# A change to a kernel

A Trainium2 kernel in raw Bass. Each change is traced through the code before it is run; then its result is given, and at the end why.

## The inputs

From the reference program:

~~~python
kernel_name = 'mk_seq_preln_d2_jaxref_r4_d866c9'
~~~

The reference program's inputs, by name, type and shape:

~~~text
L0_attn_x: float32 [16, 512, 256]
L0_attn_w_qkv: float32 [256, 768]
L0_attn_b_qkv: float32 [768]
L0_attn_w_out: float32 [256, 256]
L0_attn_b_out: float32 [256]
L0_ffn_U1: float32 [256, 64]
L0_ffn_V1: float32 [64, 1024]
L0_ffn_b1: float32 [1024]
L0_ffn_U2: float32 [1024, 64]
L0_ffn_V2: float32 [64, 256]
L0_ffn_b2: float32 [256]
L1_attn_Wqkv: float32 [16, 48]
L1_attn_bqkv: float32 [48]
L1_attn_Wr: float32 [256, 256]
L1_attn_br: float32 [256]
L1_ffn_w_up: float32 [1024, 256]
L1_ffn_w_down: float32 [256, 1024]
~~~

## The kernel

This version passes the check below. Parts that the changes do not touch are left out, as marked.

~~~python
from contextlib import ExitStack
import numpy as np
import concourse.bass as bass
from concourse import mybir
F32 = mybir.dt.float32
BF16 = mybir.dt.bfloat16
ALU = mybir.AluOpType
ACT = mybir.ActivationFunctionType
AX_X = mybir.AxisListType.X
P = 128
Q_PARTS = (0, 0, 1, 0, 2, 1)
K_PARTS = (0, 1, 0, 2, 0, 1)
MASK_SCORE = -1.0e9
MASK_DENOM = -1.0e18
# ... lines 15 to 22 stand in the diff
    f[:, F_IDENT:F_IDENT + P] = np.eye(P)
    f[:, F_TRI:F_TRI + P] = i[:, None] >= i[None, :]
    f[:, F_ONES:F_ONES + P] = 1.0
    f[i, F_NORM + i // 16] = -0.5
    for t in range(4):
        f[:, F_COUNT + t] = 512 - (t * P + i)
    b = np.zeros((P, B_COLS), np.float32)
# ... lines 30 to 36 stand in the diff
    def __init__(self, e):
        self.e, self.passed = e, {}
    def wait_ge(self, sem, value):
        name = sem.name
        if value > self.passed.get(name, 0):
            self.e.wait_ge(sem, value)
            self.passed[name] = value
def semaphores(nc, ctx, stage, names):
    return {n: ctx.enter_context(nc.semaphore(f"{stage}_{n}")) for n in names.split()}
class Net:
    def __init__(self, nc, ctx, B, L, D):
        self.nc, self.B, self.L, self.D = nc, B, L, D
        self.T = L // P
# ... lines 50 to 59 left out
        self.ident = self.cf[:, F_IDENT:F_IDENT + P]
        self.ones = self.cf[:, F_ONES:F_ONES + P]
        self.ident_b = self.cb[:, B_IDENT:B_IDENT + P]
    def xb(self, b):
        return self.x[:, b * self.T:(b + 1) * self.T, :]
    def mask(self, at):
        return self.cb[:, at:at + P]
# ... lines 67 to 75 left out
    def pair_stats(self, q, b, pair, stats, stats_sem, aggr_sem):
        use = 2 * b + pair
# ... lines 78 to 86 left out
    for tt in range(2):
# ... lines 88 to 91 left out
H, HD = 16, 16
HALF = 8
GROUP = 4
# ... lines 95 to 99 left out
    for pair in range(2):
# ... lines 101 to 106 left out
UNITS = units_of_group()
N_UNITS = len(UNITS)
PAIR_UNITS = N_UNITS // 2
HALF_UNITS = 2 * N_UNITS
WHERE = {(h, ib): (u, off) for u, segs in enumerate(UNITS) for h, ib, off in segs}
# ... lines 112 to 114 left out
S_BUFS, INV_BUFS, PROB_BUFS = 10, 6, 13
# ... lines 116 to 126 left out
def product(e, net, n, bank, qs, ks, rows, mask, stacks=2):
    g, u = divmod(n, N_UNITS)
    s = (g // 2) % stacks
    for k, (h, ib, off) in enumerate(UNITS[u]):
# ... lines 131 to 137 left out
def attend(e, g, part, o_bank, values_ones, prob, bufs=PROB_BUFS, stacks=2):
    vs, base = (g // 2) % stacks, g * N_UNITS
    for ib in ATTEND[part]:
        for jb in range(ib + 1):
            for h in range(GROUP):
                u, off = WHERE[h, ib]
# ... lines 144 to 148 left out
class AttentionWeights:
    def __init__(self, net, ctx, kind, args):
        self.net, self.kind, self.args = net, kind, args
# ... lines 152 to 155 left out
        self.bias_qk = sb("bias_qk", [P, 4 if ratio else 2])
        self.bias_v = sb("bias_v", [P, D])
# ... lines 158 to 164 left out
    def load(self, q):
# ... lines 166 to 171 left out
        else:
# ... lines 173 to 178 left out
            for h in range(H):
                q.e.dma_start(self.bias_v[:, h * HD:(h + 1) * HD],
                              a["b_in"][2 * HD:3 * HD].partition_broadcast(P)).then_inc(self.sem, 16)
        q.e.dma_start(self.w_o[:, :, :], a["w_o"].rearrange("(c p) n -> p c n", p=P)).then_inc(self.sem, 16)
        q.e.dma_start(self.bias_o[:, :], a["b_o"].partition_broadcast(P)).then_inc(self.sem, 16)
def load_start(net, ctx, x_dram, cf_dram, cb_dram, weights):
    nc = net.nc
    net.x_loaded = [ctx.enter_context(nc.semaphore(f"x{b}_loaded")) for b in range(net.B)]
    s = semaphores(nc, ctx, "start", "const_b const_f")
    with nc.sbuf_tensor("stage_b", [P, B_COLS], F32) as stage, nc.Block() as block:
        @block.sync
        def _(e):
            q = Seq(e)
            row = lambda b: x_dram[b].rearrange("(t p) d -> p t d", p=P)
            e.dma_start(net.xb(0), row(0)).then_inc(net.x_loaded[0], 16)
# ... lines 194 to 196 left out
            e.dma_start(net.xb(1), row(1)).then_inc(net.x_loaded[1], 16)
        @block.vector
        def _(e):
            q = Seq(e)
            e.memset(net.eps_ln[:, :], 1e-5)
            q.wait_ge(s["const_b"], 16)
            q.wait_ge(s["const_f"], 16)
# ... lines 204 to 219 stand in the diff
def ratio_row_at(n, rows):
    for step, at in enumerate(RATIO_ROW):
        b, off = divmod(n - at, 2 * HALF_UNITS)
        if off == 0 and 0 <= b < rows:
            return b, step
    return None, None
def ratio_prep_at(n, halves):
    half, at = divmod(n, HALF_UNITS)
    what = PREP_AT[half % 2].get(at)
    if what in ("x0", "x1"):
        return (half // 2 + 1, 0, what) if half // 2 + 1 < halves // 2 else None
    return (*divmod(half + 1, 2), what) if what and half + 1 < halves else None
def ratio_part_at(n, slots, rows):
    for part, at in enumerate(slots):
        b, off = divmod(n - at, 2 * HALF_UNITS)
        if off == 0 and 0 <= b < rows:
            return b, part
    return None, None
def ratio_post_uses(total):
    order = []
    for n in range(total + 2 * HALF_UNITS):
        g = ratio_group_at(n, total // N_UNITS)
        if g is not None:
            order.append(("group", g))
        b, step = ratio_row_at(n, total // HALF_UNITS // 2)
        if b is not None:
            order.append((("turned", "projected")[step % 2], b, step // 2))
# ... lines 247 to 253 stand in the diff
            order.append(("denoms", n + DENOM_LEAD))
        step = ratio_prep_at(n, halves)
        if step:
            b, m, what = step
            order.append(("prep", ratio_prep(b, what if what[0] == "x" else f"{what}{m}")))
        g = ratio_group_at(n, total // N_UNITS)
        if g is not None:
            order.append(("group", g))
        b, at = ratio_row_at(n, halves // 2)
        if b is not None:
            order.append((("turned", "projected")[at % 2], b, at // 2))
    return order
def ratio_attention(net, w, x_dram):
    nc, B, L, D, T = net.nc, net.B, net.L, net.D, net.T
    halves, total = 2 * B, 2 * B * HALF_UNITS
    post = ratio_post_uses(total)
    uses = ratio_shared_uses(total)
    use_at = {use: i for i, use in enumerate(uses)}
    with ExitStack() as ctx:
# ... lines 273 to 276 left out
        xnT = sb("xn_T", [P, 2, L])
# ... lines 278 to 281 left out
        values_ones = sb("v_ones", [P, 2, T, HALF, 32])
# ... lines 283 to 288 left out
        sq = sb("squares", [P, 2, L])
        n_parts = sb("n_parts", [64, 3, L], BF16)
        inv = sb("inverse", [P, INV_BUFS, L])
        scores = sb("scores", [P, S_BUFS, L])
        dram = lambda n, sh: nc.dram_tensor(f"ratio_{n}", sh, BF16, kind="Internal").ap()
        part_dram = [[dram(f"parts_{c}{i}", [3, HD, HALF, L]) for i in range(2)] for c in "qk"]
        norm_dram = [[dram(f"norms_{c}{i}", [3, HALF, L]) for i in range(2)] for c in "qk"]
        bk = net.banks
# ... lines 297 to 311 stand in the diff
            e = q.e
            def turn_x(b, pair):
# ... lines 314 to 327 stand in the diff
                i.then_inc(s["prep_filled"])
            def norm_rows(half):
                b, m = divmod(half, 2)
# ... lines 331 to 357 stand in the diff
                    q.wait_ge(*gathered(n // HALF_UNITS))
                q.wait_ge(s["maxima"], n - 1)
# ... lines 360 to 392 stand in the diff
                                     w.w_o[:, c, :], start=(c == 0), stop=(c == 1))
                i.then_inc(s["post_filled"])
            def prepare(b, m, what):
                if what[0] == "x":
                    turn_x(b, int(what[1]))
                if what in sides:
# ... lines 399 to 413 stand in the diff
                if n < total:
                    dots(n)
                if 0 <= n - BACK_LAG < total:
                    turn(n - BACK_LAG)
                if n + DENOM_LEAD < total:
                    denoms(n + DENOM_LEAD)
                step = ratio_prep_at(n, halves)
# ... lines 421 to 426 left out
                if b is not None:
                    (project_row if step % 2 else turn_row)(b, step // 2)
# ... lines 429 to 435 stand in the diff
            e = q.e
            def inverse(n):
                q.wait_ge(s["denoms"], n + 1)
                q.wait_ge(s["weighed"], n - INV_BUFS + 1)
                e.activation(inv[:, n % INV_BUFS, :], shared("denoms", n)[:, :], ACT.Ln, scale=-2.0, bias=EPS_RATIO).then_inc(s["log_den"])
                if n % 2:
                    both = inv[:, n % INV_BUFS - 1:n % INV_BUFS + 1, :]
                    q.wait_ge(s["log_den"], n + 1)
                    e.activation(both, both, ACT.Exp, scale=-1.0).then_inc(s["inverse"])
            def exponential(n):
                wd = width(UNITS[n % N_UNITS])
                q.wait_ge(s["turned"], n + 1)
                if n >= PROB_BUFS:
                    q.wait_ge(s["attended"], attended_by(n - PROB_BUFS))
                e.activation(prob[:, n % PROB_BUFS, 0:wd], exp_banks[n % 2][:, 0:wd], ACT.Exp).then_inc(s["prob"])
            def keep_group(g):
                q.wait_ge(s["attended"], 3 * g + 3)
                if g:
                    q.wait_ge(s["post_filled"], post["group", g - 1])
                e.activation(o_group[:, :], o_bank[:, :], ACT.Copy).then_inc(s["o_group"])
            def root(b):
                cols = slice(b * T, (b + 1) * T)
                q.wait_ge(s["bn_aggr"], 2 * b + 2)
                e.activation(net.rstd[:, cols], net.mean_var[:, cols, 1], ACT.Ln, bias=net.eps_ln[:, :]).then_inc(s["log_var"])
                q.wait_ge(s["log_var"], b + 1)
                e.activation(net.rstd[:, cols], net.rstd[:, cols], ACT.Exp, scale=-0.5).then_inc(s["rstd"])
            def keep_x(b, pair):
                q.wait_ge(s["prep_filled"], ratio_prep(b, f"x{pair}"))
                e.activation(xnT[:, :, pair * 256:(pair + 1) * 256],
                             prepared(b, f"x{pair}")[:, :].rearrange("p (c t) -> p c t", c=2), ACT.Copy).then_inc(s["prep_read"])
            def split(half, side):
                b, m = divmod(half, 2)
                bias = w.bias_qk[:, 2 * side + m:2 * side + m + 1]
                q.wait_ge(w.sem, w.loaded)
                q.wait_ge(s["prep_filled"], ratio_prep(b, f"{sides[side]}{m}"))
                q.wait_ge(s[f"parts_{sides[side]}"], 48 * half)
                filled = prepared(b, f"{sides[side]}{m}")
                e.activation(parts[:, side, 0, :], filled[:, :], ACT.Identity, bias=bias).then_inc(s["hi"])
                q.wait_ge(s["prep_filled"], ratio_prep(b - 1, f"n{m}") if b else 0)
                e.activation(sq[:, side, :], filled[:, :], ACT.Square, bias=bias).then_inc(s["squares"])
            def norm(half):
                b, m = divmod(half, 2)
                q.wait_ge(s["prep_filled"], ratio_prep(b, f"n{m}"))
                q.wait_ge(s["norms_q"], 16 * half)
                q.wait_ge(s["norms_k"], 16 * half)
                e.activation(n_parts[:, 0, :], prepared(b, f"n{m}")[0:64, :], ACT.Copy).then_inc(s["norm_hi"])
            def keep_row(b, pair):
                q.wait_ge(s["post_filled"], post["turned", b, pair])
                e.activation(oT[:, :, :], shared("turned", b, pair)[:, :].rearrange("p (c t) -> p c t", c=2), ACT.Copy).then_inc(s["post_read"])
            def prepare(b, m, what):
                if what[0] == "x":
                    keep_x(b, int(what[1]))
                if what in sides:
                    split(2 * b + m, sides.index(what))
                if what == "n":
                    norm(2 * b + m)
            e.preload_act_table_set("natural_log_exp_and_others")
            root(0)
            keep_x(0, 0)
            keep_x(0, 1)
            split(0, 0)
            split(0, 1)
            norm(0)
            for n in range(DENOM_LEAD):
                inverse(n)
            for n in range(total + 2 * HALF_UNITS):
                half, at = divmod(n, HALF_UNITS)
                if 0 <= n - BACK_LAG < total:
                    exponential(n - BACK_LAG)
                if n + DENOM_LEAD < total:
                    inverse(n + DENOM_LEAD)
                step = ratio_prep_at(n, halves)
                if step:
                    prepare(*step)
                if half % 2 == 0 and at == R_ROOT_AT and half // 2 + 1 < B:
                    root(half // 2 + 1)
                b, step = ratio_row_at(n, B)
# ... lines 513 to 517 left out
        def dve(q):
            e = q.e
            def normal(b, pair):
# ... lines 521 to 523 left out
                q.wait_ge(s["prep_filled"], ratio_prep(b, "x0") if pair else ratio_prep(b - 1, "x1") if b else 0)
                for tt in range(2):
                    t = b * T + 2 * pair + tt
                    i = e.tensor_scalar(xn[:, tt, :], net.x[:, t, :], net.mean_var[:, t, 0:1],
                                        net.rstd[:, t:t + 1], ALU.subtract, ALU.mult)
# ... lines 529 to 535 stand in the diff
                q.wait_ge(s["prep_read"], ratio_prep(half // 2, f"{sides[side]}{m}"))
                q.wait_ge(s[f"parts_{sides[side]}"], 48 * half)
                e.tensor_copy(parts[:, side, 1, :], rest[:, :]).then_inc(s["mid"])
            def norm(half):
                q.wait_ge(s["norm_hi"], half + 1)
                q.wait_ge(s["norm_lo"], half)
                e.tensor_tensor(n_rest[:, :], prepared(half // 2, f"n{half % 2}")[0:64, :], n_parts[:, 0, :], ALU.subtract).then_inc(s["prep_read"])
                q.wait_ge(s["prep_read"], ratio_prep(half // 2, f"n{half % 2}"))
# ... lines 544 to 561 stand in the diff
                q.wait_ge(s["inverse"], n // 2 + 1)
                q.wait_ge(s["turned"], n - S_BUFS + 1)
                e.tensor_tensor(scores[:, n % S_BUFS, 0:wd], dot_banks[n % 2][:, 0:wd], inv[:, n % INV_BUFS, 0:wd],
                                ALU.mult).then_inc(s["weighed"])
            def maxima(n):
                pair = n // PAIR_UNITS
                q.wait_ge(s["weighed"], n + 1)
                q.wait_ge(s["lessened"], (pair + 1 - M_BUFS) * PAIR_UNITS)
                for h, ib, off in UNITS[n % N_UNITS]:
                    at, c = slice(off, off + (ib + 1) * P), m_col(h, ib)
                    seg = scores[:, n % S_BUFS, at]
                    i = e.tensor_tensor_reduce(seg, dot_banks[n % 2][:, at], seg, 1.0, 0.0, ALU.mult, ALU.max,
                                               mx[:, pair % M_BUFS, c:c + 1])
                i.then_inc(s["maxima"])
            def finish_group(g):
# ... lines 577 to 579 left out
                q.wait_ge(s["post_filled"], post["group", g])
                if g:
                    q.wait_ge(s["post_read"], post["group", g - 1])
                e.reciprocal(rec[:, :, :], view[:, :, :, HD]).then_inc(s["rec_den"])
                q.wait_ge(s["rec_den"], g + 1)
                if b:
                    q.wait_ge(s["post_filled"], post["turned", b - 1, 1])
                e.tensor_tensor(out, view[:, :, :, 0:HD], rec[:, :, :].unsqueeze(3).to_broadcast([P, T, GROUP, HD]),
                                ALU.mult).then_inc(s["post_read"])
            def add_row(b, pair):
                xs = net.x[:, b * T + 2 * pair:b * T + 2 * pair + 2, :]
                q.wait_ge(s["post_filled"], post["projected", b, pair])
                q.wait_ge(s["x_bias"], T * (b + 1))
                e.tensor_tensor(xs, shared("projected", b, pair)[:, :].rearrange("p (t d) -> p t d", t=2), xs, ALU.add).then_inc(s["post_read"])
            def stats(b, pair):
                q.wait_ge(net.x_loaded[b], 16)
                net.pair_stats(q, b, pair, net.stats_in, s["bn_stats"], s["bn_aggr"])
            def prepare(b, m, what):
                if what in sides:
# ... lines 599 to 606 stand in the diff
            normal(0, 0)
            normal(0, 1)
            e.memset(ones(qs), TWO_ONES).then_inc(s["q_ones"])
# ... lines 610 to 617 stand in the diff
                half, at = divmod(n, HALF_UNITS)
                if n < total:
                    weigh(n)
                    maxima(n)
                step = ratio_prep_at(n, halves)
                if step:
                    prepare(*step)
                if half % 2 == 0 and at in R_XN_AT and half // 2 + 1 < B:
                    normal(half // 2 + 1, R_XN_AT.index(at))
                if half % 2 and at in R_STATS_AT and half // 2 + 2 < B:
                    stats(half // 2 + 2, R_STATS_AT.index(at))
# ... lines 629 to 635 left out
                if b is not None:
                    q.wait_ge(s["post_read"], post["projected", b, pair])
                    net.pair_stats(q, b, pair, net.stats_out, s["out_stats"], s["out_aggr"])
        def pool(q):
            e = q.e
            def split(half, side):
                q.wait_ge(s["mid"], 2 * half + side + 1)
                e.tensor_tensor(parts[:, side, 2, :], rest[:, :], parts[:, side, 1, :], ALU.subtract).then_inc(s["lo"])
# ... lines 644 to 646 left out
            def less(n):
                pair = n // PAIR_UNITS
                q.wait_ge(s["maxima"], n + 1)
                for h, ib, off in UNITS[n % N_UNITS]:
                    w, c = (ib + 1) * P, m_col(h, ib)
# ... lines 652 to 662 stand in the diff
            e.memset(values_ones[:, :, :, :, HD:32], 1.0).then_inc(s["v_ones"])
            split(0, 0)
            split(0, 1)
            norm(0)
# ... lines 667 to 672 stand in the diff
                b, t = ratio_part_at(n, RATIO_BIAS, B)
                if b is not None:
# ... lines 675 to 677 left out
                    e.tensor_tensor(xs, xs, w.bias_o[:, :], ALU.add).then_inc(s["x_bias"])
        def sp(q):
            e = q.e
            def send_parts(half, side):
                q.wait_ge(s["lo"], 2 * half + side + 1)
                q.wait_ge(s["hi"], 2 * half + side + 1)
                if half >= 2:
                    q.wait_ge(*gathered(half - 2))
                for part in range(3):
                    e.dma_start(part_dram[side][half % 2][part].rearrange("d h t -> h d t"),
                                parts[:, side, part, :]).then_inc(s[f"parts_{sides[side]}"], 16)
# ... lines 689 to 712 left out
            first, second, all_heads = slice(0, GROUP), slice(GROUP, HALF), slice(0, HALF)
# ... lines 714 to 734 left out
        with nc.Block() as block:
            @block.sync
            def _(e):
                sp(Seq(e))
            @block.scalar
            def _(e):
                act(Seq(e))
            @block.vector
            def _(e):
                dve(Seq(e))
            @block.gpsimd
            def _(e):
                pool(Seq(e))
            @block.tensor
            def _(e):
                pe(Seq(e))
ZEROED_LAG = 18
FOLD_PROBS = 12
# ... lines 753 to 763 stand in the diff
FOLD_SLOT = 1
def group_at(n, groups):
    g, at = divmod(n - GROUPS_FROM, N_UNITS)
    return g if at == 0 and 0 <= g < groups else None
def row_at(n, rows):
    for step, at in enumerate(ROW_STEPS):
        b, off = divmod(n - at, 2 * HALF_UNITS)
        if off == 0 and 0 <= b < rows:
            return b, step
    return None, None
def bias_at(n, rows):
    for t in range(4):
        b, off = divmod(n - BIAS_FROM - t, 2 * HALF_UNITS)
# ... lines 777 to 779 left out
def out_stats_at(n, rows):
    for pair, at in enumerate(OUT_STATS):
        b, off = divmod(n - at, 2 * HALF_UNITS)
# ... lines 783 to 785 left out
def fold_uses(total):
    order = []
# ... lines 788 to 792 left out
        b, at = row_at(n, total // HALF_UNITS // 2)
# ... lines 794 to 800 left out
def zeroed_prep_uses(B):
    halves = 2 * B
    order = [("x", 0, 0), ("x", 0, 1), ("q", 0), ("k", 0), ("v", 0), ("s", 0)]
    for n in range(halves * HALF_UNITS):
        half, at = divmod(n, HALF_UNITS)
# ... lines 806 to 816 left out
def zeroed_attention(net, w):
    nc, B, L, D, T = net.nc, net.B, net.L, net.D, net.T
    halves, total = 2 * B, 2 * B * HALF_UNITS
    post = fold_uses(total)
    prep = zeroed_prep_uses(B)
    with ExitStack() as ctx:
# ... lines 823 to 826 left out
        xnT = sb("xn_T", [P, 2, L])
# ... lines 828 to 830 left out
        values_ones = sb("v_ones", [P, STACKS, T, HALF, 32])
# ... lines 832 to 852 left out
        sides = "qk"
        gathered = lambda half: (s[f"gathered{half % STACKS}"], 16 * 12 * (half // STACKS + 1))
        folded = lambda pair: (s[f"m_folded{pair % 4}"], 16 * (pair // 4 + 1))
        by_head = lambda a: a.rearrange("p (h d) -> p h d", h=HALF)
        def pe(q):
# ... lines 858 to 866 left out
            def values(half):
                q.wait_ge(s["prep_read"], prep["v", half] - 1)
                for t in range(T):
                    i = e.matmul(prep_bank[:, t * P:(t + 1) * P], xnT[:, half % 2, t * P:(t + 1) * P], w.w_in[:, 2, :],
                                 start=True, stop=True)
                i.then_inc(s["prep_filled"])
            def suffix_sums(half):
                vs = half % STACKS
                blocks = prep_bank[:, :].rearrange("p (t h d) -> p t h d", t=T, h=HALF)
# ... lines 876 to 880 left out
                e.matmul(blocks[:, 2, :, :], net.ones, values_ones[:, vs, T - 1, :, 0:HD], start=False, stop=True,
                         skip_group_check=True).then_inc(s["prep_filled"])
            def dots(n):
# ... lines 884 to 888 left out
            def shift(n):
                g, u = divmod(n, N_UNITS)
                pair, bank, st = n // PAIR_UNITS, exp_banks[n % 2], (g // 2) % STACKS
                q.wait_ge(*folded(pair))
                q.wait_ge(s["prob"], n - 1)
                first = True
                for h, ib, off in UNITS[u]:
                    wd, hh = (ib + 1) * P, (g % 2) * GROUP + h
                    for jb in range(ib + 1):
                        i = e.matmul(bank[:, off + jb * P:off + (jb + 1) * P], ks[0:STACK + FOLD_ROWS, st, hh, jb * P:(jb + 1) * P],
                                     qs[0:STACK + FOLD_ROWS, st, hh, ib * P:(ib + 1) * P], start=first, stop=True, skip_group_check=True)
                        first = False
# ... lines 901 to 961 left out
        def act(q):
# ... lines 963 to 972 left out
            def split(half, side):
                q.wait_ge(w.sem, w.loaded)
                q.wait_ge(s["prep_filled"], prep[sides[side], half])
                q.wait_ge(s[f"parts_{sides[side]}"], 48 * half)
                e.activation(parts[:, side, 0, :], prep_bank[:, :], ACT.Identity, bias=w.bias_qk[:, side:side + 1]).then_inc(s["hi"])
# ... lines 978 to 990 left out
            def exponential(n):
                wd = width(UNITS[n % N_UNITS])
# ... lines 993 to 1061 left out
        def dve(q):
# ... lines 1063 to 1071 left out
            def split(half, side):
                at = 2 * half + side
                q.wait_ge(s["hi"], at + 1)
                q.wait_ge(s["lo"], at)
                e.scalar_tensor_tensor(out=rest[:, :], in0=prep_bank[:, :], scalar=w.bias_qk[:, side:side + 1],
                                       in1=parts[:, side, 0, :], op0=ALU.add, op1=ALU.subtract).then_inc(s["prep_read"])
            def values(half):
                m = half % 2
                bias = by_head(w.bias_v[:, m * P:(m + 1) * P])
                q.wait_ge(w.sem, w.loaded)
                q.wait_ge(s["v_ones"], 1)
                q.wait_ge(s["prep_filled"], prep["v", half])
                q.wait_ge(s["attended"], 3 * 2 * (half - STACKS + 1))
                q.wait_ge(s["prep_filled"], prep["s", half - STACKS] if half >= STACKS else 0)
                e.tensor_tensor(values_ones[:, half % STACKS, :, :, 0:HD], prep_bank[:, :].rearrange("p (t h d) -> p t h d", t=T, h=HALF),
                                bias.unsqueeze(1).to_broadcast([P, T, HALF, HD]), ALU.add).then_inc(s["prep_read"])
            def maxima(n):
                pair, bank = n // PAIR_UNITS, dot_banks[n % 3]
# ... lines 1090 to 1098 left out
            def finish_group(g):
# ... lines 1100 to 1103 left out
                q.wait_ge(s["post_filled"], post["group", g])
                q.wait_ge(s["masked_part"], g + 1)
                q.wait_ge(s["o_tok"], g)
                e.tensor_tensor(rec[:, :, :], view[:, :, :, HD], cnt, ALU.add).then_inc(s["den_sum"])
                e.tensor_tensor(sums, view[:, :, :, 0:HD], sums, ALU.add).then_inc(s["post_read"])
# ... lines 1109 to 1111 left out
                q.wait_ge(s["post_read"], post["group", g])
                if b > 1:
                    q.wait_ge(s["post_filled"], post["turned", b - 2, 1])
                e.tensor_tensor(out, sums, rec[:, :, :].unsqueeze(3).to_broadcast([P, T, GROUP, HD]), ALU.mult).then_inc(s["o_tok"])
            def add_row(b, pair):
                xs = net.x[:, b * T + 2 * pair:b * T + 2 * pair + 2, :]
                q.wait_ge(s["post_filled"], post["projected", b, pair])
                q.wait_ge(s["x_bias"], T * (b + 1))
                e.tensor_tensor(xs, post_bank[:, :].rearrange("p (t d) -> p t d", t=2), xs, ALU.add).then_inc(s["post_read"])
# ... lines 1121 to 1133 stand in the diff
            split(0, 1)
            values(0)
            e.memset(ks[STACK:P, :, :, :].rearrange("p s h t -> p (s h t)").bitcast(F32), TWO_ONES).then_inc(s["k_ones"])
            for n in range(total + 4 * HALF_UNITS):
                half, at = divmod(n, HALF_UNITS)
                pair, i = divmod(n, PAIR_UNITS)
                if n < total:
                    maxima(n)
                if half < halves:
# ... lines 1143 to 1150 left out
                if b is not None:
                    q.wait_ge(s["post_read"], post["projected", b, half_row])
                    net.pair_stats(q, b, half_row, net.stats_out, s["out_stats"], s["out_aggr"])
        def pool(q):
            e = q.e
            def split(half, side):
                q.wait_ge(s["mid"], 2 * half + side + 1)
                e.tensor_tensor(parts[:, side, 2, :], rest[:, :], parts[:, side, 1, :], ALU.subtract).then_inc(s["lo"])
# ... lines 1159 to 1177 left out
            def split_maxima(pair):
                ms = pair % FOLDS
                part = lambda k: m_parts[:, pair % TURNED, 8 * k:8 * k + 8]
                q.wait_ge(s["maxima"], (pair + 1) * PAIR_UNITS)
# ... lines 1182 to 1184 left out
                if pair >= TURNED:
                    q.wait_ge(s["post_filled"], post["maxima", pair - TURNED])
# ... lines 1187 to 1195 left out
            def keep(n):
                units = UNITS[n % N_UNITS]
                to = prob[:, n % FOLD_PROBS, :].rearrange("p (k t) -> p k t", k=T)
                diagonal = to[:, 1::2, :] if len({ib for _, ib, _ in units}) < len(units) else to[:, T - len(units):T, :]
# ... lines 1200 to 1209 stand in the diff
            e.memset(values_ones[:, :, :, :, HD:32], 1.0).then_inc(s["v_ones"])
            q.wait_ge(s["v_ones"], 1)
            e.memset(m_parts[:, :, :], 0.0).then_inc(s["m_zero"])
            split(0, 0)
            split(0, 1)
# ... lines 1215 to 1217 left out
            e.affine_select(drop[:, L - P:L], drop[:, L - P:L], [[-1, P]], ALU.is_gt, low, 0, 1).then_inc(s["dropped"])
            for n in range(total + 4 * HALF_UNITS):
# ... lines 1220 to 1226 left out
                if b is not None:
# ... lines 1228 to 1230 left out
                    e.tensor_tensor(xs, xs, w.bias_o[:, :], ALU.add).then_inc(s["x_bias"])
# ... lines 1232 to 1264 left out
        with nc.Block() as block:
            @block.sync
            def _(e):
                sp(Seq(e))
            @block.scalar
            def _(e):
                act(Seq(e))
            @block.vector
            def _(e):
                dve(Seq(e))
            @block.gpsimd
            def _(e):
                pool(Seq(e))
            @block.tensor
            def _(e):
# ... lines 1280 to 1288 left out
        self.net, self.args = net, args
# ... lines 1290 to 1292 left out
def lowrank_feed_forward(net, args, ternary, zeroed):
    nc, B, L, D, T = net.nc, net.B, net.L, net.D, net.T
    n_slots = B * FC
    PREP_AT, OUT_AT, STATS_AT = {"xa": 2, "xb": 4, "rank": 6}, (3, 5), (4, 7)
    W_FIRST, TURNS = 17, 16
# ... lines 1298 to 1300 left out
    order = [(0, "xa"), (0, "xb"), (0, "rank")]
    for n in range(n_slots):
        b, f = divmod(n, FC)
        for what, at in PREP_AT.items():
# ... lines 1305 to 1311 left out
    prep = {use: i + 1 for i, use in enumerate(order)}
    post = lambda b, pair: 2 * b + pair + 1
    with ExitStack() as ctx:
# ... lines 1315 to 1320 left out
        xnT = sb("lowrank_xn_T", [P, 2, 2, L])
# ... lines 1322 to 1339 left out
        def pe(q):
# ... lines 1341 to 1358 left out
            def quantise(step):
# ... lines 1360 to 1364 left out
                if W_FIRST <= step < W_FIRST + TURNS:
                    k, row, col = turns[step - W_FIRST]
# ... lines 1367 to 1414 left out
        def act(q):
            e = q.e
            e.activation(scale[:, :], net.mean_var[:, :, 1], ACT.Sqrt, bias=net.eps_ln[:, :]).then_inc(s["std"])
            for n in range(n_slots):
# ... lines 1419 to 1422 left out
                e.activation(hidden[:, n % H_BUFS, :], h_banks[n % 4][:, :], ACT.Gelu_apprx_tanh,
                             bias=b1[:, f:f + 1]).then_inc(s["gelu"])
                step = weight_step(n) - W_FIRST
                if 0 <= step < TURNS:
                    k, row, col = turns[step]
# ... lines 1428 to 1430 left out
        def dve(q):
# ... lines 1432 to 1449 left out
                e.tensor_copy(rank_in[:, b % 2, :], prep_bank[:, :]).then_inc(s["prep_read"])
# ... lines 1451 to 1472 left out
                    e.tensor_scalar(w_th[:, k, 1:2], prep_bank[:, 0:1], 1.0 / (F * D), 0.5, ALU.mult, ALU.mult).then_inc(s["prep_read"])
# ... lines 1474 to 1479 left out
            def add(b, pair):
# ... lines 1481 to 1483 left out
                e.tensor_tensor(xs, post_bank[:, :].rearrange("p (t d) -> p t d", t=2), xs, ALU.add).then_inc(s["post_read"])
# ... lines 1485 to 1506 left out
        def pool(q):
            e = q.e
            def bias(b):
# ... lines 1510 to 1547 left out
        with nc.Block() as block:
            @block.sync
            def _(e):
                sp(Seq(e))
            @block.scalar
            def _(e):
                act(Seq(e))
            @block.vector
            def _(e):
                dve(Seq(e))
            @block.gpsimd
            def _(e):
                pool(Seq(e))
            @block.tensor
            def _(e):
# ... lines 1563 to 1566 left out
def ternary_feed_forward(net, ternary, result):
    nc, B, L, D, T = net.nc, net.B, net.L, net.D, net.T
    n_slots = B * FC
    with ExitStack() as ctx:
# ... lines 1571 to 1581 left out
        sq = sb("squares", [P, 2, L])
        total = sb("square_sum", [P, 2, L])
# ... lines 1584 to 1654 left out
            def square(n):
                b, f = divmod(n, FC)
                to = sq[:, n % 2, :]
                if f == 0:
                    q.wait_ge(s["h_rows"], b - 1)
                    to = total[:, b % 2, :]
                else:
                    used = n - 4 if f == 2 else n - 2
                    if used > 0:
                        q.wait_ge(s["h_summed"], summed(used))
                e.activation(to, h_banks[n % H_BANKS][:, :], ACT.Square).then_inc(s["h_squared"])
# ... lines 1666 to 1799 left out
def two_layer_kernel(nc, a, out):
    B, L, D = a["L0_attn_x"].shape
    with ExitStack() as ctx:
        net = Net(nc, ctx, B, L, D)
# ... lines 1804 to 1833 left out
~~~

## The check

Each version is built for the chip and then run in the instruction-level simulator with its race detector on. The run must end, and the outputs must be finite and agree with the reference within bounds. A version can fail by a data race, a semaphore race, a deadlock, NaN or inf, wrong values, a read of memory that it has not written, or a refusal by the build. The simulator fills memory that was never written with NaN and refuses most reads of bytes that still belong to an earlier tile. The race detector takes semaphore waits and drains, with what follows from them, as order. Queue order serves between TensorE's matmuls and transposes, except in the row-tile case below; on another engine it does not order a compute instruction's write after an earlier compute instruction's read, whatever the distance. It also counts as data races, when nothing orders them, two engines on one PSUM bank and 32-partition quadrant, reads included; two matmuls from different row tiles of one tiling mode into one bank and quadrant; and two Pool instructions in which different Q7 cores both read or both write the same 16 partitions, the cores being counted from each operand's start partition. A wait on an engine's compute instruction covers its earlier compute instructions. Most reads of SBUF or PSUM bytes last written under another tensor's name are refused, padding included.

## Change 1, to the kernel above

~~~diff
--- before.py
+++ after.py
@@ -15,8 +15,8 @@
 MASK_DROP = -1.0e30
 F_IDENT, F_TRI, F_ONES, F_NORM, F_COUNT = 0, 128, 256, 384, 416
 F_COLS = 420
-B_IDENT, B_DENOM, B_SCORE, B_MAX1 = 0, 128, 256, 384
-B_COLS = 512
+B_IDENT, B_DENOM, B_MAX1 = 0, 128, 256
+B_COLS = 384
 def constants():
     f = np.zeros((P, F_COLS), np.float32)
     i = np.arange(P)
@@ -30,7 +30,6 @@
     row, col = i[:, None], i[None, :]
     b[:, B_IDENT:B_IDENT + P] = np.eye(P)
     b[:, B_DENOM:B_DENOM + P] = MASK_DENOM * (col > row)
-    b[:, B_SCORE:B_SCORE + P] = MASK_SCORE * (row > col)
     b[:, B_MAX1:B_MAX1 + P] = MASK_DROP * (col >= row)
     return f, b
 class Seq:
@@ -204,16 +203,20 @@
             e.tensor_copy(net.cb[:, :], stage[:, :])
 RATIO_SEMS = """bn_stats bn_aggr out_stats out_aggr log_var rstd xn prep_filled prep_read hi squares mid lo
     norm_hi norm_mid norm_lo parts_q parts_k norms_q norms_k gathered_first gathered0 gathered1 q_ones k_ones v_ones
-    denoms log_den inverse dots weighed maxima lessened post_filled post_read
+    denoms log_den inverse dots weighed maxima lessened masked post_filled post_read
     turned prob attended o_group rec_den x_bias"""
-PREP_AT = ({2: "q", 4: "k", 6: "n", 9: "va", 12: "vb", 16: "x0"}, {0: "x1", 2: "q", 4: "k", 6: "n", 9: "va", 13: "vb"})
+PREP_AT = ({2: "q", 4: "k", 6: "n", 9: "v", 16: "x0"}, {0: "x1", 2: "q", 4: "k", 6: "n", 9: "v"})
 R_ROOT_AT, R_XN_AT, R_STATS_AT = 3, (14, 18), (15, 17)
 RATIO_GROUP, RATIO_ROW = BACK_LAG + N_UNITS + 5, (53, 55, 57, 59)
 RATIO_BIAS, RATIO_OUT_STATS = (44, 46, 48, 50), (56, 60)
 SHARED = 3
+RATIO_PREPS = ["x0", "x1"] + [f"{k}{m}" for m in range(2) for k in ("q", "k", "n", "v")]
 def ratio_prep(b, what):
-    order = ["x0", "x1"] + [f"{k}{m}" for m in range(2) for k in ("q", "k", "n", "va", "vb")]
-    return len(order) * b + order.index(what) + 1
+    return len(RATIO_PREPS) * b + RATIO_PREPS.index(what) + 1
+def ratio_squares(use):
+    b, what = divmod(use - 1, len(RATIO_PREPS))
+    side, m = RATIO_PREPS[what][0], int(RATIO_PREPS[what][-1] != "0")
+    return 2 * (2 * b + m) + "qk".index(side) + 1 if side in "qk" else 0
 def ratio_group_at(n, groups):
     g, at = divmod(n - RATIO_GROUP, N_UNITS)
     return g if at == 0 and 0 <= g < groups else None
@@ -247,7 +250,7 @@
     return {use: i + 1 for i, use in enumerate(order)}
 def ratio_shared_uses(total):
     halves = total // HALF_UNITS
-    order = [("prep", ratio_prep(0, what)) for what in ("x0", "x1", "q0", "k0", "n0", "va0", "vb0")]
+    order = [("prep", ratio_prep(0, what)) for what in ("x0", "x1", "q0", "k0", "n0", "v0")]
     order += [("denoms", n) for n in range(DENOM_LEAD)]
     for n in range(total + 2 * HALF_UNITS):
         if n + DENOM_LEAD < total:
@@ -297,15 +300,17 @@
         shared_banks, dot_banks, exp_banks, o_bank = (bk[0], bk[6], bk[7]), bk[1:3], bk[3:5], bk[5]
         shared = lambda *use: shared_banks[use_at[use] % SHARED]
         prepared = lambda b, what: shared("prep", ratio_prep(b, what))
-        def left(*use):
+        def wait_left(q, *use):
             if use_at[use] < SHARED:
-                return s["prep_read"], 0
+                return
             last = uses[use_at[use] - SHARED]
             if last[0] == "denoms":
-                return s["log_den"], last[1] + 1
-            if last[0] == "prep":
-                return s["prep_read"], last[1]
-            return s["post_read"], post[last]
+                q.wait_ge(s["log_den"], last[1] + 1)
+            elif last[0] == "prep":
+                q.wait_ge(s["prep_read"], last[1])
+                q.wait_ge(s["squares"], ratio_squares(last[1]))
+            else:
+                q.wait_ge(s["post_read"], post[last])
         sides = "qk"
         gathered = lambda half: (s[f"gathered{half % 2}"], 16 * (14 * (half // 2 + 1) - 2 * (half % 2 == 0)))
         def pe(q):
@@ -314,14 +319,14 @@
                 use = ratio_prep(b, f"x{pair}")
                 q.wait_ge(s["xn"], 2 * b + pair + 1)
                 q.wait_ge(s["prep_read"], use - 1)
-                q.wait_ge(*left("prep", use))
+                wait_left(q, "prep", use)
                 turn_blocks(e, shared("prep", use), lambda t: xn[:, t % 2, :], pair, net.ident).then_inc(s["prep_filled"])
             def project(half, side):
                 b, m = divmod(half, 2)
                 q.wait_ge(w.sem, w.loaded)
                 use = ratio_prep(b, f"{sides[side]}{m}")
                 q.wait_ge(s["prep_read"], use - 1)
-                q.wait_ge(*left("prep", use))
+                wait_left(q, "prep", use)
                 for c in range(2):
                     lo = side * D + m * P
                     i = e.matmul(shared("prep", use)[:, :], w.w_in[:, c, lo:lo + P], xnT[:, c, :], start=(c == 0), stop=(c == 1))
@@ -331,27 +336,26 @@
                 q.wait_ge(s["squares"], 2 * half + 2)
                 use = ratio_prep(b, f"n{m}")
                 q.wait_ge(s["prep_read"], use - 1)
-                q.wait_ge(*left("prep", use))
+                wait_left(q, "prep", use)
                 for side in range(2):
                     i = e.matmul(shared("prep", use)[32 * side:32 * side + 32, :], net.cf[:, F_NORM:F_NORM + 32], sq[:, side, :],
                                  start=True, stop=True, skip_group_check=True)
                 i.then_inc(s["prep_filled"])
-            def values(half, pair):
+            def values(half):
                 b, m = divmod(half, 2)
-                use = ratio_prep(b, f"v{'ab'[pair]}{m}")
+                use = ratio_prep(b, f"v{m}")
                 q.wait_ge(s["prep_read"], use - 1)
-                q.wait_ge(*left("prep", use))
-                for tt in range(2):
-                    t = 2 * pair + tt
+                wait_left(q, "prep", use)
+                for t in range(T):
                     for c in range(2):
-                        i = e.matmul(shared("prep", use)[:, tt * P:(tt + 1) * P], xnT[:, c, t * P:(t + 1) * P],
+                        i = e.matmul(shared("prep", use)[:, t * P:(t + 1) * P], xnT[:, c, t * P:(t + 1) * P],
                                      w.w_in[:, c, 2 * D + m * P:2 * D + (m + 1) * P], start=(c == 0), stop=(c == 1))
                 i.then_inc(s["prep_filled"])
             def denoms(n):
                 q.wait_ge(s["gathered_first"], 16 * 14)
                 if n >= N_UNITS:
                     q.wait_ge(*gathered(n // HALF_UNITS))
-                q.wait_ge(*left("denoms", n))
+                wait_left(q, "denoms", n)
                 product(e, net, n, shared("denoms", n), qs, ks, STACK + 2 * NORM_ROWS, B_DENOM).then_inc(s["denoms"])
             def dots(n):
                 if n >= N_UNITS:
@@ -360,33 +364,26 @@
                 product(e, net, n, dot_banks[n % 2], qs, ks, STACK, None).then_inc(s["dots"])
             def turn(n):
                 bank = exp_banks[n % 2]
-                q.wait_ge(s["lessened"], n + 1)
+                q.wait_ge(s["masked"], n + 1)
                 q.wait_ge(s["prob"], n - 1)
-                first = True
-                for _, ib, off in UNITS[n % N_UNITS]:
-                    wd = (ib + 1) * P
-                    for jb in range(ib + 1):
-                        at = slice(off + jb * P, off + (jb + 1) * P)
-                        e.matmul(bank[:, at], scores[:, n % S_BUFS, at], net.ident,
-                                 is_transpose=True, start=first, stop=False, skip_group_check=True)
-                        first = False
-                    i = e.matmul(bank[:, off + wd - P:off + wd], net.ident_b, net.mask(B_SCORE),
-                                 start=False, stop=True, skip_group_check=True)
+                for t in range(T):
+                    at = slice(t * P, (t + 1) * P)
+                    i = e.transpose(bank[:, at], scores[:, n % S_BUFS, at], net.ident)
                 i.then_inc(s["turned"])
             def turn_group(g):
                 q.wait_ge(s["o_group"], g + 1)
                 q.wait_ge(s["post_read"], post["group", g] - 1)
-                q.wait_ge(*left("group", g))
+                wait_left(q, "group", g)
                 for t in range(T):
                     i = e.transpose(shared("group", g)[:, t * P:(t + 1) * P], o_group[:, t * P:(t + 1) * P], net.ident)
                 i.then_inc(s["post_filled"])
             def turn_row(b, pair):
                 q.wait_ge(s["post_read"], post["turned", b, pair] - 1)
-                q.wait_ge(*left("turned", b, pair))
+                wait_left(q, "turned", b, pair)
                 turn_blocks(e, shared("turned", b, pair), lambda t: o_tok[:, t, :], pair, net.ident).then_inc(s["post_filled"])
             def project_row(b, pair):
                 q.wait_ge(s["post_read"], post["projected", b, pair] - 1)
-                q.wait_ge(*left("projected", b, pair))
+                wait_left(q, "projected", b, pair)
                 for tt in range(2):
                     for c in range(2):
                         i = e.matmul(shared("projected", b, pair)[:, tt * D:(tt + 1) * D], oT[:, c, tt * P:(tt + 1) * P],
@@ -399,15 +396,14 @@
                     project(2 * b + m, sides.index(what))
                 if what == "n":
                     norm_rows(2 * b + m)
-                if what[0] == "v":
-                    values(2 * b + m, "ab".index(what[1]))
+                if what == "v":
+                    values(2 * b + m)
             turn_x(0, 0)
             turn_x(0, 1)
             project(0, 0)
             project(0, 1)
             norm_rows(0)
-            values(0, 0)
-            values(0, 1)
+            values(0)
             for n in range(DENOM_LEAD):
                 denoms(n)
             for n in range(total + 2 * HALF_UNITS):
@@ -429,7 +425,7 @@
                 g, part = divmod(n - BACK_LAG - N_UNITS, N_UNITS)
                 if 0 <= g < total // N_UNITS and part < len(ATTEND):
                     q.wait_ge(s["prob"], (g + 1) * N_UNITS)
-                    q.wait_ge(s["prep_read"], ratio_prep(g // 4, f"vb{g // 2 % 2}"))
+                    q.wait_ge(s["prep_read"], ratio_prep(g // 4, f"v{g // 2 % 2}"))
                     q.wait_ge(s["o_group"], g)
                     attend(e, g, part, o_bank, values_ones, prob).then_inc(s["attended"])
         def act(q):
@@ -529,7 +525,7 @@
                 i.then_inc(s["xn"])
             def split(half, side):
                 m, at = half % 2, 2 * half + side
-                q.wait_ge(s["squares"], at + 1)
+                q.wait_ge(s["hi"], at + 1)
                 q.wait_ge(s["lo"], at)
                 e.scalar_tensor_tensor(out=rest[:, :], in0=prepared(half // 2, f"{sides[side]}{m}")[:, :], scalar=w.bias_qk[:, 2 * side + m:2 * side + m + 1],
                                        in1=parts[:, side, 0, :], op0=ALU.add, op1=ALU.subtract).then_inc(s["prep_read"])
@@ -544,18 +540,17 @@
                 q.wait_ge(s["norms_q"], 16 * half)
                 q.wait_ge(s["norms_k"], 16 * half)
                 e.tensor_copy(n_parts[:, 1, :], n_rest[:, :]).then_inc(s["norm_mid"])
-            def values(half, pair):
+            def values(half):
                 b, m = divmod(half, 2)
-                by_head = lambda a: a.rearrange("p (h d) -> p h d", h=HALF)
+                use = ratio_prep(b, f"v{m}")
+                by_head = lambda a: a.rearrange("p (t h d) -> p t h d", t=T, h=HALF)
+                bias = w.bias_v[:, m * P:(m + 1) * P].rearrange("p (h d) -> p h d", h=HALF)
                 q.wait_ge(w.sem, w.loaded)
                 q.wait_ge(s["v_ones"], 1)
-                use = ratio_prep(b, f"v{'ab'[pair]}{m}")
                 q.wait_ge(s["prep_filled"], use)
                 q.wait_ge(s["attended"], 3 * (2 * half - 2))
-                for tt in range(2):
-                    i = e.tensor_tensor(values_ones[:, half % 2, 2 * pair + tt, :, 0:HD], by_head(shared("prep", use)[:, tt * P:(tt + 1) * P]),
-                                        by_head(w.bias_v[:, m * P:(m + 1) * P]), ALU.add)
-                i.then_inc(s["prep_read"])
+                e.tensor_tensor(values_ones[:, half % 2, :, :, 0:HD], by_head(shared("prep", use)[:, :]),
+                                bias.unsqueeze(1).to_broadcast([P, T, HALF, HD]), ALU.add).then_inc(s["prep_read"])
             def weigh(n):
                 wd = width(UNITS[n % N_UNITS])
                 q.wait_ge(s["dots"], n + 1)
@@ -599,8 +594,8 @@
                     split(2 * b + m, sides.index(what))
                 if what == "n":
                     norm(2 * b + m)
-                if what[0] == "v":
-                    values(2 * b + m, "ab".index(what[1]))
+                if what == "v":
+                    values(2 * b + m)
             ones = lambda stack: stack[STACK:P, :, :, :].rearrange("p s h t -> p (s h t)").bitcast(F32)
             stats(0, 0)
             stats(0, 1)
@@ -610,8 +605,7 @@
             split(0, 0)
             split(0, 1)
             norm(0)
-            values(0, 0)
-            values(0, 1)
+            values(0)
             stats(1, 0)
             stats(1, 1)
             for n in range(total + 2 * HALF_UNITS):
@@ -652,11 +646,18 @@
                     seg = scores[:, n % S_BUFS, off:off + w]
                     i = e.tensor_tensor(seg, seg, mx[:, pair % M_BUFS, c:c + 1].to_broadcast([P, w]), ALU.subtract)
                 i.then_inc(s["lessened"])
+            def mask(n):
+                blocks = [off // P + ib for _, ib, off in UNITS[n % N_UNITS]]
+                to = scores[:, n % S_BUFS, :].rearrange("p (k t) -> p k t", k=T)
+                diagonal = to[:, blocks[0]:T:max(blocks[-1] - blocks[0], 1), :]
+                q.wait_ge(s["lessened"], n + 1)
+                e.affine_select(diagonal, diagonal, [[0, 2]][:len(blocks) - 1] + [[-1, P]], ALU.is_ge, dropped, 0, 1).then_inc(s["masked"])
             def prepare(b, m, what):
                 if what in sides:
                     split(2 * b + m, sides.index(what))
                 if what == "n":
                     norm(2 * b + m)
+            dropped = e.to_reg(MASK_SCORE)
             ones = lambda stack: stack[STACK:P, :, :, :].rearrange("p s h t -> p (s h t)").bitcast(F32)
             e.memset(ones(ks), TWO_ONES).then_inc(s["k_ones"])
             q.wait_ge(s["k_ones"], 1)
@@ -667,6 +668,8 @@
             for n in range(total + 2 * HALF_UNITS):
                 if n < total:
                     less(n)
+                if 0 < n <= total:
+                    mask(n - 1)
                 step = ratio_prep_at(n, halves)
                 if step:
                     prepare(*step)
@@ -753,11 +756,11 @@
 ATTEND_LAG = 11
 STACKS, FOLDS, TURNED = 3, 8, 3
 FOLD_ROWS = 3
-Z_ROOT_AT, Z_XN_AT, Z_TURN_AT, Z_VALUES_AT, Z_SUFFIX_AT = 0, (3, 6), (6, 9), 3, 19
-Z_SPLIT_AT, Z_REST_AT, Z_MID_AT, Z_LO_AT = (11, 15), (12, 16), (13, 17), (14, 18)
+Z_ROOT_AT, Z_XN_AT, Z_TURN_AT, Z_VALUES_AT, Z_SPLIT_AT, Z_MID_AT, Z_SUFFIX_AT = 1, (5, 8), (8, 11), 0, (13, 16), (15, 18), 19
 GROUPS_FROM, ROW_STEPS = ZEROED_LAG + ATTEND_LAG + 7, (71, 81, 91, 101)
-Z_SECOND_AT, Z_SECOND_REST_AT, Z_SECOND_MID_AT, Z_SECOND_LO_AT = (1, 5), (2, 6), (3, 7), (4, 8)
-Z_TAILS_AT = 7
+Z_SECOND_AT = (2, 5)
+Z_SECOND_MID_AT = (4, 7)
+Z_TAILS_AT = 4
 BIAS_FROM = 57
 OUT_STATS = (84, 104)
 TURN_MAX_SLOT = 4
@@ -1121,13 +1124,13 @@
             def prepare(half, at):
                 if half + 1 < halves and at == Z_VALUES_AT:
                     values(half + 1)
-                if half == 0 and at in Z_SECOND_REST_AT:
-                    split(1, Z_SECOND_REST_AT.index(at))
+                if half == 0 and at in Z_SECOND_AT:
+                    split(1, Z_SECOND_AT.index(at))
                 if half % 2 == 0 and half + 2 < halves:
                     if at in Z_XN_AT:
                         normal(half // 2 + 1, Z_XN_AT.index(at))
-                if half + 2 < halves and at in Z_REST_AT:
-                    split(half + 2, Z_REST_AT.index(at))
+                if half + 2 < halves and at in Z_SPLIT_AT:
+                    split(half + 2, Z_SPLIT_AT.index(at))
             normal(0, 0)
             normal(0, 1)
             split(0, 0)
@@ -1200,10 +1203,10 @@
                 q.wait_ge(s["prob"], n + 1)
                 e.affine_select(diagonal, diagonal, [[0, 2]][:len(units) - 1] + [[1, P]], ALU.is_gt, zero, 0, -1).then_inc(s["kept"])
             def prepare(half, at):
-                if half == 0 and at in Z_SECOND_LO_AT:
-                    split(1, Z_SECOND_LO_AT.index(at))
-                if half + 2 < halves and at in Z_LO_AT:
-                    split(half + 2, Z_LO_AT.index(at))
+                if half == 0 and at in Z_SECOND_MID_AT:
+                    split(1, Z_SECOND_MID_AT.index(at))
+                if half + 2 < halves and at in Z_MID_AT:
+                    split(half + 2, Z_MID_AT.index(at))
                 if half + 1 < halves and at == Z_TAILS_AT:
                     add_tails(half + 1)
             zero, low = e.to_reg(0.0), e.to_reg(MASK_DROP)
~~~

### Trace

1. Hunks in order.
- Constants: `B_SCORE` goes, `B_MAX1` moves to 256, `B_COLS` becomes 384, and the mask rows in `b` go.
- Semaphores: `masked` is added. Preps: `va`/`vb` merge into `v`, so `RATIO_PREPS` has 10 names. `ratio_squares` is new.
- `ratio_shared_uses`: start list with `v0`.
- `left` becomes `wait_left`, with an extra `squares` wait.
- PE: `values(half)` fills a whole bank; `turn` waits on `masked` and transposes four blocks without a mask matmul.
- DVE `split` waits on `hi` instead of `squares`; DVE `values` is one instruction.
- Pool: new `mask(n)` on `scores`, register `dropped`.
- Zeroed stage: slot constants move, and `prepare` on DVE and Pool uses new slot names.

2. Constants. `b` is `np.zeros((P, B_COLS))`, and its columns are 0..127, 128..255 and 256..383. All 384 are inside the new width. The only printed reader of `B_SCORE` was the matmul removed from `turn`. Closed.

3. Prep numbering. `RATIO_PREPS` = x0, x1, q0, k0, n0, v0, q1, k1, n1, v1. For b = 0: q0 is 3, k0 is 4, v0 is 6, v1 is 10; x0 of b = 1 is 11. `prep_read` gets one increment per use: `keep_x` on ACT, and `split`, `norm` and `values` on DVE. PE waits for `use - 1` before each fill, so increments stay in sequence. The count of ten per row matches ten fills.

4. `ratio_squares`. Use 3: divmod(2, 10) gives q0, m = 0, result 1. Use 4: k0, result 2. Use 7: q1, result 2*(0+1)+0+1 = 3. Use 13 (b = 1, q0): 2*2+0+1 = 5. These match ACT's squares in order half, side. x, n and v return 0, which `Seq` skips. So refilling a bank waits for both the DVE read and the ACT Square. That protects the next writer; it does not order the two readers with each other.

5. `values` on PE. Each of the four blocks of 128 columns runs c = 0, 1 with start on c = 0. Each block's accumulation ends before the next begins, so clearing the bank's bits does no harm. The output is 512 fp32, one bank. DVE writes `[P, T, HALF, HD]` from one PSUM input and an SBUF broadcast: legal.

6. DVE `split`, the wait that moved. ACT `split` issues
`e.activation(parts[:, side, 0, :], filled[:, :], ACT.Identity, bias=bias).then_inc(s["hi"])`, then a `prep_filled` wait, then
`e.activation(sq[:, side, :], filled[:, :], ACT.Square, bias=bias).then_inc(s["squares"])`.
Both read the PSUM bank `prepared(b, ...)`. DVE now does `q.wait_ge(s["hi"], at + 1)` and `q.wait_ge(s["lo"], at)`, then `scalar_tensor_tensor(... in0=prepared(half // 2, ...))`, reading that same bank over 128 partitions. Does anything order the Square against it?

7. First trip, half 0, side 0, at = 0. Start order: use 1 (x0) bank 0, use 2 bank 6, use 3 (q0) is `use_at` 2, so bank 7. ACT's Identity raises `hi` to 1. DVE waits `hi` >= 1 and `lo` >= 0 (skipped) and may start reading bank 7. ACT's next instruction is the Square on bank 7; its wait is `prep_filled` 0, skipped. ACT has no wait on `prep_read` there, so DVE before Square is not enforced; DVE has no wait on `squares`, so Square before DVE is not enforced either.

8. Could another wait of DVE imply the Square? Before `split(0, 0)` DVE ran `normal`, whose inputs precede the projection, and `q_ones`. None follows `squares`. For side 1, at = 1: `lo` >= 1 comes from Pool's `split(0, 0)`, which waits on `mid`, which follows DVE's own read. It carries nothing about `squares` 2. For a middle trip, half 2, side 0 (at = 4), `hi` >= 5 covers ACT's earlier instructions, including Square 4, but Square 5 comes after it. In the last half, 2B-1, the relation is the same.

9. The Trainium skill's PSUM text says ScalarE reading alongside VectorE reading one bank and quadrant raises a collision, and colliding reads return wrong data. The check counts reads too. The removed `squares` wait was the only ordering.

10. Pool `mask`. Units: 4 heads times (1+2+3+4) = 40 blocks over ten units if each is four wide; the zeroed `keep` uses the same shape, though `units_of_group` is left out. For (ib 1, off 0) and (ib 1, off 256) the diagonal blocks are 1 and 3, slice `1:4:2`. For ib 3 alone: 3, slice `3:4:1`. Pattern -1 with channel multiplier 1 keeps p >= t, query not before key, as intended. It waits `lessened` n + 1 before its in-place write; operands are SBUF, legal for Pool.

11. `turn` waits `masked` n + 1; Pool does mask(0) at n = 1 and mask(total-1) at n = total, inside the loop. `weigh` reuses a slot after `turned`, which follows `masked`. The four `e.transpose` calls into one bank do not accumulate. The order less(n) then mask(n-1) needs only maxima(n), so no cycle shows.

12. Zeroed stage. `split` on DVE waits `hi`, and ACT there reads `prep_bank` only once, in the Identity, so the same wait suffices. New slots for DVE (13, 16) and Pool (15, 18) keep order. The use order and the PE and ACT loops are left out, so deadlock there cannot be checked fully.

13. Weighing. The ratio stage's first preparation already leaves ACT's Square and DVE's subtraction on the same bank with nothing between them, on every schedule as far as waits go. It comes in the first stage, before any doubt in the zeroed slots. The forecast is a data race on a PSUM bank.

Verdict before the run: it fails with a data race (chance of passing: 5 in 100).

### Result

The version failed with a data race.

~~~text
PsumBankConflict: PSUM bank conflict (core 0): DVE READ(bank7) and the earlier Activation READ(bank7) both use PSUM bank 7, partitions 0-31, and nothing orders them: the earlier instruction is Activation instruction #6 and engine DVE is only synchronized with Activation instructions through #5.
Prior Instruction I-1239 : ACT Activation out=[dt.float32@ratio_squares_set:[[1024, 128], [1, 512]]] in=[dt.float32@bank7_set:[[512, 128], [1, 512]], dt.float32@ratio_bias_qk_set:[[4, 128], [1, 1]], 1, 0] func=ActivationFunctionType.Square  update:S[ratio_squares]++1
Current Instruction I-5896 : DVE TensorScalarPtr wait:S[ratio_hi]>=1 out=[dt.float32@ratio_rest_set:[[512, 128], [1, 512]]] in=[dt.float32@bank7_set:[[512, 128], [1, 512]], dt.float32@ratio_bias_qk_set:[[4, 128], [1, 1]], dt.bfloat16@ratio_parts_set:[[3072, 128], [1, 512]]] op0=AluOpType.add reverse0=False op1=AluOpType.subtract reverse1=False apply_transpose=False is_tensor_scalar_addr=False is_scalar_tensor_tensor=True is_tensor_tensor_scan=False negate_second_output=False  update:S[ratio_prep_read]++1
~~~

## Trying a fix

Steps 6 to 9 found it: ACT's first Square (I-1239, Activation instruction #6) and DVE's `scalar_tensor_tensor` (I-5896) both read bank 7. The DVE wait on `ratio_hi` >= 1 reaches Activation #5, the Identity. DVE must wait for `squares` itself, because the wait in `wait_left` holds only PE.

~~~diff
--- before.py
+++ after.py
@@ -526,5 +526,5 @@
             def split(half, side):
                 m, at = half % 2, 2 * half + side
-                q.wait_ge(s["hi"], at + 1)
+                q.wait_ge(s["squares"], at + 1)
                 q.wait_ge(s["lo"], at)
                 e.scalar_tensor_tensor(out=rest[:, :], in0=prepared(half // 2, f"{sides[side]}{m}")[:, :], scalar=w.bias_qk[:, 2 * side + m:2 * side + m + 1],
~~~

Square number `at + 1` follows Identity number `at + 1` on ACT, so waiting for it orders both before DVE reads the bank and `parts`. Square needs only an older norm fill from PE, so the wait should close no cycle; the passing kernel had it. What remains is anything the first fault hid: the Pool `mask` with its strided select, the four full transposes per unit, and the moved slots of the zeroed stage, whose PE and ACT loops are not fully printed. Chance of passing: 86 in 100.

The patched version passed the check.

The run confirms that the restored `squares` wait orders ACT's Square before DVE's read, a cure; nothing ran on a chip. The forecast's "Square needs only an older norm fill from PE" is incomplete: through the Identity ahead of it on ACT, the Square also needs its own projection, the loaded weights and the earlier sends of `parts`. Given up is DVE's start right after `hi`, and the `squares` wait in `wait_left` is now implied by `prep_read`. Making the Square wait for DVE's `prep_read` would also order the two reads, but whether it closes a cycle rests partly on left-out lines.

## Why change 1 failed

The rule: no two engines may use one PSUM bank and 32-partition quadrant without an order, reads included. It comes from the check, and the Trainium skill's PSUM page says the same. Before the change, DVE's `squares` wait in `split` gave that order.

A chip would be harmed when the reads overlap: the page measured ScalarE-read against VectorE-read raising `PSUM_COLLISION`, mostly with wrong data. This kernel on a chip: not run.

The trace in hindsight. Steps 6 to 8 decided it.

One detail is false: step 1 says that "the mask rows in `b` go", but the diff removes only the `B_SCORE` line, and the `B_DENOM` and `B_MAX1` lines stay. Nothing later rests on it.

Step 10's unit count rests on the left-out `units_of_group`, as it says. Step 12's "reads `prep_bank` only once" also leans on what follows `split` in left-out lines, and its deadlock doubt was left open.

The patched version passed with `mask`, the merged `values` and the zeroed-stage slots untouched by the patch, which settles those doubts for the simulator only.

To carry over. When a wait is moved to an earlier increment of the same producer engine, list every later instruction of that engine that still touches the same PSUM bank and quadrant, reads included, and find the wait that orders each against the new reader.
